# A change to a kernel

A Trainium2 kernel in raw Bass. Each change is traced through the code before it is run; then its result is given, and at the end why.

## The inputs

From the reference program:

~~~python
kernel_name = 'mk_hybrid_d2_jaxref_r8_579e51'
~~~

The reference program's inputs, by name, type and shape:

~~~text
L0_attn_a_x: float32 [2, 1024, 128]
L0_attn_a_W_in: float32 [128, 512]
L0_attn_a_conv_w: float32 [256, 1, 4]
L0_attn_a_conv_b: float32 [256]
L0_attn_a_W_dt: float32 [256, 256]
L0_attn_a_b_dt: float32 [256]
L0_attn_a_W_B: float32 [256, 64]
L0_attn_a_W_C: float32 [256, 64]
L0_attn_a_D: float32 [256]
L0_attn_a_W_out: float32 [256, 128]
L0_attn_b_Q: float32 [128, 64]
L0_attn_b_K: float32 [128, 64]
L0_attn_b_V: float32 [128, 64]
L0_attn_b_O: float32 [128, 64]
L0_ffn_wqkv: float32 [2, 128, 1536]
L0_ffn_q_scale: float32 [2, 64]
L0_ffn_k_scale: float32 [2, 64]
L0_ffn_wo: float32 [2, 512, 128]
L0_ffn_ln_g: float32 [2, 128]
L0_ffn_ln_b: float32 [2, 128]
L0_ffn_w1: float32 [2, 128, 682]
L0_ffn_b1: float32 [2, 682]
L0_ffn_w2: float32 [2, 341, 128]
L0_ffn_b2: float32 [2, 128]
L1_attn_a_Wq: float32 [128, 128]
L1_attn_a_bq: float32 [128]
L1_attn_a_Wk: float32 [128, 128]
L1_attn_a_bk: float32 [128]
L1_attn_a_Wv: float32 [128, 128]
L1_attn_a_bv: float32 [128]
L1_attn_a_Wo: float32 [128, 128]
L1_attn_a_bo: float32 [128]
L1_attn_b_Wq: float32 [16, 128, 64]
L1_attn_b_Wk: float32 [16, 128, 64]
L1_attn_b_Wv: float32 [16, 128, 64]
L1_attn_b_Wp: float32 [1024, 128]
L1_attn_b_bp: float32 [128]
L1_attn_b_rel_table: float32 [33, 16]
L1_ffn_weights: float32 [128, 128]
L1_ffn_scale: float32 [128]
L1_ffn_bias: float32 [128]
~~~

## The kernel

This version passes the check below. Parts that the changes do not touch are left out, as marked.

~~~python
from contextlib import ExitStack
import numpy as np
import concourse.bass as bass
from concourse import mybir
from concourse.alu_op_type import AluOpType as ALU
ACT = mybir.ActivationFunctionType
F32 = mybir.dt.float32
BF16 = mybir.dt.bfloat16
AX_X = mybir.AxisListType.X
ds = bass.ds
P = 128
B, S = 2, 1024
GW = 512
NG = B * S // GW
GB = S // GW
NT = B * S // P
TB = S // P
EPS = 1e-5
# ... lines 19 to 29 left out
DEPTH, HEADS, DH, WINDOW = 2, 8, 64, 64
CH = HEADS // 2
HID = 341
HC = 3
# ... lines 34 to 38 left out
RH, RD = 16, 8
REL = 16
NEAR = P + REL
# ... lines 42 to 48 left out
def build(nc, ins, out, last=99):
    ctx = ExitStack()
    with ctx:
# ... lines 52 to 59 left out
        def sb(name, shape, dt=F32):
            return ctx.enter_context(nc.sbuf_tensor(name, shape, dt))
        def sem(name):
            return ctx.enter_context(nc.semaphore(name))
        ps = ctx.enter_context(nc.psum_tensor("ps", [P, 8, GW], F32))
        bank = [ps[:, i, :] for i in range(8)]
        parts = nc.dram_tensor("parts", (6, B * P, S), BF16, kind="Internal").ap()
        bias_rows = nc.dram_tensor("bias_rows", (16, P + NEAR), F32, kind="Internal").ap()
        xT = sb("xT", [P, B, S])
        nT = sb("nT", [P, B, S])
# ... lines 70 to 75 left out
        cols = sb("cols", [P, 4])
# ... lines 77 to 79 left out
        def gate(eng, extra=0):
# ... lines 81 to 84 left out
        def group(t, g):
            return t[:, g // GB, (g % GB) * GW:(g % GB + 1) * GW]
# ... lines 87 to 130 left out
                        .then_inc(self.rstd_ready, 1)
        ln_x = Layernorm("ln", xT, nT)
# ... lines 133 to 140 stand in the diff
            sp.dma_start(identb[:, :], ins["identb"]).then_inc(const_loaded, 16)
            sp.dma_start(meanw[:, :], ins["meanw"]).then_inc(const_loaded, 16)
            sp.dma_start(headw[:, :], ins["headw"]).then_inc(const_loaded, 16)
        def load_pe(pe):
            pe.wait_ge(const_loaded, 64)
            pe.wait_ge(in_loaded, 16)
            for t in range(NT):
                mm = pe.transpose(bank[t // 4][:, (t % 4) * P:(t % 4 + 1) * P], xin[:, t, :], ident[:, :])
                if t % 4 == 3:
                    mm.then_inc(xpose_ready, 1)
# ... lines 151 to 164 stand in the diff
            ("xct", [P, HALVES, B, P]), ("uu", [P, B, INNER]), ("ee", [P, B, INNER]),
            ("dtt", [P, B, INNER]), ("dtx", [P, B, INNER]), ("bcs", [P, B, P]), ("bct", [P, 2 * B, P]),
# ... lines 167 to 169 left out
        w_dbc = wm[:, WM_DBC:WM_OUT].rearrange("p (h n) -> p h n", h=HALVES)
        w_out = wm[:, WM_OUT:WM_V].rearrange("p (h n) -> p h n", h=HALVES)
# ... lines 172 to 183 stand in the diff
        NY = NL + 3
        class Mamba:
            def sp(self, sp):
                for dst, src in ((wm[:, :], ins["wm"]), (qmat[:, :, :], ins["qmat"]), (gmask[:, :, :], ins["gmask"]),
                                 (bdt[:, :], ins["b_dt"].partition_broadcast(P))):
                    sp.dma_start(dst, src).then_inc(mw_loaded, 16)
            def pe(self, pe):
# ... lines 191 to 203 left out
                with pe.Fori(0, TB) as c:
                    pe.wait_ge(xct_ready, HALVES * (c + 1))
                    pe.wait_ge(h_done, 2 * c)
# ... lines 207 to 317 left out
            def dve(self, v):
# ... lines 319 to 333 left out
                with v.Fori(0, TB) as c:
# ... lines 335 to 356 left out
                    for i in range(1, NY - 1):
                        v.wait_ge(y_ready, NY * c + i + 1)
                        v.wait_ge(e_ready, NQ * c + i)
                        if i == 1:
                            v.wait_ge(y_used, (NY - 1) * c + 1)
                        v.tensor_tensor(tv[:, i % 3, :, :], ev[:, (i - 1) % 3, :, :],
                                        bank[i % 3][:, :].rearrange("p (b i) -> p b i", b=B), ALU.mult).then_inc(y_used, 1)
                        v.wait_ge(y_used, (NY - 1) * c + i + 1)
                        v.wait_ge(acc_done, (NY - 2) * c + i - 1)
                        v.tensor_tensor(ya[:, :, :], ya[:, :, :], tv[:, i % 3, :, :], ALU.add).then_inc(acc_done, 1)
                    v.wait_ge(e_ready, NQ * c + NQ)
                    v.tensor_tensor(hst[0:STATE, :, :], hst[0:STATE, :, :], ev[0:STATE, (NQ - 1) % 3, :, :], ALU.mult)\
                        .then_inc(h_done, 1)
                    v.wait_ge(h_done, 2 * c + 1)
                    v.wait_ge(y_ready, NY * c + NY)
                    v.tensor_tensor(hst[0:STATE, :, :], hst[0:STATE, :, :],
                                    bank[(NY - 1) % 3][0:STATE, :].rearrange("p (b i) -> p b i", b=B), ALU.add)\
                        .then_inc(h_done, 1)
                    v.wait_ge(h_done, 2 * c + 2)
                    v.wait_ge(yt_ready, c + 1)
                    for h in range(HALVES):
                        v.scalar_tensor_tensor(tv[:, h, :, 0:P], xc[:, h, :, ds(c * P, P)], conv_v[:, h, 5:6],
                                               bank[3][:, h * B * P:(h + 1) * B * P].rearrange("p (b t) -> p b t", b=B),
                                               ALU.mult, ALU.add).then_inc(out_done, 1)
                        v.wait_ge(out_done, 4 * c + 2 * h + 1)
                        v.tensor_tensor(zs[:, h, :, ds(c * P, P)], zs[:, h, :, ds(c * P, P)], tv[:, h, :, 0:P], ALU.mult)\
# ... lines 383 to 389 stand in the diff
            ("vc", [P, NT, 2, P]), ("qm", [P, 2, B * S]), ("kk", [P, B, S]), ("oT", [P, CH, B * S]),
            ("pt", [P, 3, 2, BAND]), ("rd", [P, 2, GW]), ("ab", [P, 2, 4, GW]), ("cq", [P, 2, 2, GW]),
            ("rv", [P, 2, 2, GW]), ("gl", [P, HC, GW]), ("uh", [P, HC, GW]), ("maskb", [P, 2, BAND], BF16))
# ... lines 393 to 399 left out
        class Transformer:
            def __init__(self, name):
# ... lines 402 to 404 left out
                self.preset = sem(name + "_preset")
                self.shifted = sem(name + "_shifted")
                self.wc_ready = sem(name + "_wc_ready")
                self.proj_ready = sem(name + "_proj_ready")
# ... lines 409 to 415 left out
                self.v_ready = sem(name + "_v_ready")
                self.v_copied = sem(name + "_v_copied")
                self.sim_ready = sem(name + "_sim_ready")
                self.exp_done = sem(name + "_exp_done")
                self.pv_ready = sem(name + "_pv_ready")
                self.rd_done = sem(name + "_rd_done")
                self.o_done = sem(name + "_o_done")
# ... lines 423 to 425 left out
                self.gelu_done = sem(name + "_gelu_done")
# ... lines 427 to 433 stand in the diff
                with sp.Fori(k * DEPTH, (k + 1) * DEPTH) as l:
# ... lines 435 to 437 left out
            def pool(self, p, k):
                p.memset(qm[DH:P, 0, :], 0.0).then_inc(self.preset, 1)
                p.memset(qm[0:DH, 1, :], 0.0).then_inc(self.preset, 1)
                p.wait_ge(self.preset, 5 * k + 2)
                p.memset(vc[:, :, :, :], 1.0).then_inc(self.preset, 1)
                p.wait_ge(self.preset, 5 * k + 3)
                for b in range(B):
                    p.memset(hT[DH:P, b, 0:1], 0.0).then_inc(self.preset, 1)
                p.wait_ge(self.preset, 5 * k + 5)
                with p.Fori(k * DEPTH, (k + 1) * DEPTH) as l:
                    with p.Fori(0, CH) as c:
                        n = l * CH + c
                        p.wait_ge(self.wl_loaded, 16 * l + 16)
                        p.wait_ge(self.v_ready, 4 * n)
                        p.tensor_copy(wc[:, :, :], wl_qkv[:, :, ds(c * P, P)]).then_inc(self.wc_ready, 1)
# ... lines 453 to 460 left out
            def pe(self, pe, k):
# ... lines 462 to 464 left out
                with pe.Fori(k * DEPTH, (k + 1) * DEPTH) as l:
                    with pe.Fori(0, CH) as c:
# ... lines 467 to 469 left out
                        def project(g):
                            if g == 0:
                                pe.wait_ge(self.exp_done, 16 * n)
                            for j, (w, bk) in enumerate(((1, 1), (0, 0), (3, 3), (2, 2))):
                                if g == 0 and j == 2:
                                    pe.wait_ge(self.o_done, 8 * n)
                                if g > 0:
                                    pe.wait_ge(self.ab_done, 16 * n + 4 * (g - 1) + j + 1)
                                pe.matmul(bank[bk][:, :], wc[:, w, :], group(hT, g), start=True, stop=True)\
                                    .then_inc(self.proj_ready, 1)
                        def values(g):
                            pe.wait_ge(self.v_copied, 4 * n + (g - 1 if g >= 2 else 0))
                            for t in range(4 * g, 4 * g + 4):
                                b, t0 = t // TB, (t % TB) * P
                                mm = pe.matmul(bank[6 + g % 2][:, (t % 4) * P:(t % 4 + 1) * P],
                                               hT[:, b, t0:t0 + P], wc[:, 4, :], start=True, stop=True)
                            mm.then_inc(self.v_ready, 1)
# ... lines 487 to 505 left out
                        def attend(t):
# ... lines 507 to 516 left out
                            for h in range(2):
                                first = min(w, GW - j * P)
                                mm = pe.matmul(bank[2 + 2 * h + g % 2][:, j * P:j * P + first], vc[:, t, h, :],
                                               pt[:, t % 3, h, 0:first], start=t % TB == 0, stop=j == 3,
                                               skip_group_check=True)
                                if spill:
                                    mm = pe.matmul(bank[2 + 2 * h + (g + 1) % 2][:, 0:w - first], vc[:, t, h, :],
                                                   pt[:, t % 3, h, first:w], start=True, stop=False,
                                                   skip_group_check=True)
# ... lines 526 to 571 left out
            def act(self, a, k):
                ln_x.act(a, 1 + 2 * k)
                with a.Fori(k * DEPTH, (k + 1) * DEPTH) as l:
                    with a.Fori(0, CH) as c:
# ... lines 576 to 590 left out
                        def values(g):
                            a.wait_ge(self.v_ready, 4 * n + g + 1)
                            v4 = vc[:, 4 * g:4 * g + 4, :, :].rearrange("p t h (x d) -> p t (h x) d", d=DH)
                            a.activation(v4[:, :, 0:4:3, :],
                                         bank[6 + g % 2][:, :].rearrange("p (t h d) -> p t h d", t=4, h=2),
                                         ACT.Copy).then_inc(self.v_copied, 1)
# ... lines 597 to 624 left out
                    for g in range(NG):
                        for j in range(HC):
                            a.wait_ge(self.hid_ready, 2 * HC * (NG * l + g) + j + 1)
                            a.wait_ge(self.u_done, HC * (NG * l + g - 1) + j + 1 if g else HC * NG * l)
                            a.activation(gl[:, j, :], bank[3 + j][:, :], ACT.Gelu,
                                         bias=vec[:, V_B1 + HC + j:V_B1 + HC + j + 1]).then_inc(self.gelu_done, 1)
# ... lines 631 to 633 left out
            def dve(self, v, k):
# ... lines 635 to 641 left out
                with v.Fori(k * DEPTH, (k + 1) * DEPTH) as l:
                    v.wait_ge(self.wl_loaded, 16 * l + 16)
                    shift()
                    with v.Fori(0, CH) as c:
# ... lines 646 to 672 left out
                        for g in range(NG):
                            v.wait_ge(self.pv_ready, 16 * n + 4 * g + 4)
                            for h in range(2):
                                num, bk = slice(h * DH, (h + 1) * DH), bank[2 + 2 * h + g % 2]
                                v.wait_ge(self.rd_done, 12 * n + 3 * g + 3)
                                v.tensor_tensor(oT[num, ds(c, 1), g * GW:(g + 1) * GW].rearrange("p a t -> p (a t)"),
                                                bk[num, :], rd[num, g % 2, :], ALU.mult).then_inc(self.o_done, 1)
                    for g in range(NG):
                        v.wait_ge(self.wo_ready, NG * l + g + 1)
                        v.tensor_tensor(group(nT, g), group(nT, g), bank[g][:, :], ALU.add).then_inc(self.wo_added, 1)
# ... lines 683 to 686 left out
                    for g in range(NG):
                        for j in range(HC):
# ... lines 689 to 691 left out
                            v.scalar_tensor_tensor(uh[:, j, :], bank[j][:, :], vec[:, V_B1 + j:V_B1 + j + 1],
                                                   gl[:, j, :], ALU.add, ALU.mult).then_inc(self.u_done, 1)
                        v.wait_ge(self.out_ready, NG * l + g + 1)
                        v.scalar_tensor_tensor(group(nT, g), bank[6 + g % 2][:, :], vec[:, V_B2:V_B2 + 1],
# ... lines 696 to 702 stand in the diff
            eng.wait_ge(stage_done, 4 * l + 4 * (g.n + 1))
        def end_layers(eng):
            gates[eng.engine].n += DEPTH
# ... lines 706 to 724 stand in the diff
                self.bmf = None if not bias else self.oT[:, 0:2, :].rearrange("p a t -> p (a t)")[
                    :, 0:2 * npairs * NEAR].rearrange("p (h q) -> p h q", q=NEAR)
                self.call = LN_CALLS[name]
                self.before = 1 if bias else 0
                self.loaded = sem(name + "_loaded")
                self.tab_loaded = sem(name + "_tab_loaded") if bias else None
                self.vrow_set = sem(name + "_vrow_set") if bias else None
                self.vrow_stored = sem(name + "_vrow_stored") if bias else None
                self.bmf_loaded = sem(name + "_bmf_loaded") if bias else None
                self.preset = sem(name + "_preset")
# ... lines 735 to 741 stand in the diff
                self.v_copied = per_pass["v_copied"]
                self.max_done = sem(name + "_max_done")
                self.row_ready = sem(name + "_row_ready")
# ... lines 745 to 758 stand in the diff
                    for h in range(self.nh):
                        for half in range(GB):
                            for j in range(4 * (half + 1)):
                                out.append((unit, b, h, half, j, max(j * P, half * GW), (half + 1) * GW))
                            unit += 1
                return out
            def loop(self, eng):
                return eng.Fori(0, self.np) if self.np > 1 else ExitStack()
            def sp(self, sp):
                name = self.name
                for dst, src in ((self.w[:, :, :], "w"), (self.wp[:, :, :], "wp"), (self.bp[:, :], "bp")):
                    sp.dma_start(dst, ins[name + "_" + src]).then_inc(self.loaded, 16)
                sp.dma_start(self.cmask[:, :, :], ins["cmask"]).then_inc(self.loaded, 16)
                if self.bias:
                    sp.dma_start(self.tab[:, :], ins[name + "_tab"]).then_inc(self.tab_loaded, 16)
                    sp.wait_ge(self.vrow_set, 3)
                    sp.dma_start(bias_rows, self.vrow[:, :]).then_inc(self.vrow_stored, 16)
                    sp.wait_ge(self.vrow_stored, 16)
                    for h in range(2 * self.np):
                        src = bass.AP(bias_rows.tensor, h * (P + NEAR), [[1, P], [1, NEAR]])
                        sp.dma_start(self.bmf[:, h, :], src).then_inc(self.bmf_loaded, 16)
                with self.loop(sp) as c:
# ... lines 781 to 824 stand in the diff
                with self.loop(pe) as c:
                    n = 0 if self.np == 1 else c
                    m = n + self.before
# ... lines 828 to 853 stand in the diff
                        w = (i + 1) * P
                        for a in range(0, w, GW):
                            e = min(w, a + GW)
                            pe.matmul(bank[2 * (r % 3) + a // GW][:, 0:e - a], q, self.kb[:, b * S + a:b * S + e],
                                      start=True, stop=e < w, skip_group_check=True)
# ... lines 859 to 874 stand in the diff
                        mm = pe.matmul(bank[4 + unit % 4][:, q0 - half * GW:q1 - half * GW],
                                       self.vc[:, b * TB + j, h, :], self.pt[:, s % 4, 0:q1 - q0],
                                       start=j == 0, stop=j == 4 * (half + 1) - 1, skip_group_check=True)
                        mm.then_inc(self.pv_ready, 1)
                    for s, (unit, b, h, half, j, q0, q1) in enumerate(steps):
# ... lines 880 to 892 stand in the diff
                                    mm = pe.matmul(o[:, lo - q0:hi - q0], self.cmask[:, 2, :],
                                                   self.bmc[:, part, h, lo - j * P:hi - j * P], start=False,
                                                   stop=part == 1, skip_group_check=True)
# ... lines 896 to 902 left out
                pe.wait_ge(self.o_done, units * self.np)
                pe.wait_ge(self.exp_done, ns * self.np)
                for g in range(NG):
                    for c in range(self.np):
                        mm = pe.matmul(bank[g], self.wp[:, c, :], self.oT[:, c, g * GW:(g + 1) * GW],
                                       start=c == 0, stop=c == self.np - 1)
# ... lines 909 to 940 stand in the diff
                        a.wait_ge(self.pv_ready, ns * n + last[unit] + 1)
                        a.wait_ge(self.o_done, units * n + max(unit - 1, 0))
                        a.activation(self.rd[num, unit % 2, :], bank[4 + unit % 4][den, :], ACT.Ln)\
                            .then_inc(self.rd_done, 1)
                        a.wait_ge(self.rd_done, 2 * (units * n + unit) + 1)
# ... lines 946 to 948 left out
                    for s, (unit, b, h, half, j, q0, q1) in enumerate(steps):
                        a.wait_ge(self.score_ready, ns * n + s + 1)
                        a.wait_ge(self.pv_ready, ns * n + max(s - 3, 0))
                        a.activation(self.pt[:, s % 4, 0:q1 - q0], bank[s % 4][:, 0:q1 - q0], ACT.Exp,
                                     scale=self.scale).then_inc(self.exp_done, 1)
# ... lines 954 to 958 left out
            def dve(self, v):
                nh, steps = self.nh, self.steps()
                units, ns, nr = B * nh * GB, len(self.steps()), B * nh * TB
                last = {}
                for s, st in enumerate(steps):
                    last[st[0]] = s
                ln_x.dve(v, self.call)
# ... lines 966 to 972 stand in the diff
                    v.tensor_copy(self.bm[:, 0, :, :], self.bmf[:, :, :]).then_inc(self.bm_ready, 1)
                    v.wait_ge(self.bm_ready, 1)
                    v.tensor_tensor(self.bm[:, 1, :, :], self.bmf[:, :, :], self.bm[:, 0, :, :], ALU.subtract)\
                        .then_inc(self.bm_ready, 1)
                    v.wait_ge(self.bm_ready, 2)
                with self.loop(v) as c:
                    n = 0 if self.np == 1 else c
                    m = n + self.before
# ... lines 981 to 986 stand in the diff
                        v.tensor_reduce(self.mx[:, r:r + 1], ps[:, 2 * (r % 3):2 * (r % 3) + 2, :]
                                        .rearrange("p a b -> p (a b)")[:, 0:(i + 1) * P], AX_X, ALU.max)\
                            .then_inc(self.max_done, 1)
# ... lines 990 to 995 stand in the diff
                        v.wait_ge(self.rd_done, 2 * (units * n + unit) + 2)
                        dst = self.oT[num, ds(c, 1) if self.np > 1 else slice(0, 1), (b * GB + half) * GW:(b * GB + half + 1) * GW]
                        v.tensor_tensor(dst.rearrange("p a t -> p (a t)"), bank[4 + unit % 4][num, :],
                                        self.rd[num, unit % 2, :], ALU.mult).then_inc(self.o_done, 1)
# ... lines 1000 to 1013 stand in the diff
                sp.dma_start(self.w[:, :], ins["sl_w"]).then_inc(self.loaded, 16)
                sp.dma_start(self.vec[:, :], ins["sl_v"]).then_inc(self.loaded, 16)
            def pe(self, pe, k):
# ... lines 1017 to 1019 left out
                for g in range(NG):
                    pe.matmul(bank[g], self.w[:, :], group(nT, g), start=True, stop=True).then_inc(self.ready, 1)
# ... lines 1022 to 1025 left out
            def dve(self, v, k):
# ... lines 1027 to 1029 left out
                v.tensor_scalar(self.w[:, :], self.w[:, :], -1.0, None, ALU.add).then_inc(self.signed, 1)
                ln_x.dve(v, self.call(k))
                for g in range(NG):
                    v.wait_ge(self.ready, NG * k + g + 1)
                    v.tensor_scalar(self.t[:, g, :], bank[g], self.vec[:, 0:1], self.vec[:, 1:2], ALU.mult, ALU.add)\
                        .then_inc(self.scaled, 1)
                    v.wait_ge(self.scaled, NG * k + g + 1)
# ... lines 1037 to 1043 stand in the diff
        class Rope:
            NU = B * RH // 4
            NS = GB * TB
# ... lines 1047 to 1133 left out
            def pool(self, p):
# ... lines 1135 to 1150 left out
                def values(u, par):
                    p.wait_ge(self.v_ready, B * TB)
                    p.tensor_copy(self.vc[:, par, :, :, 0:8], self.vall[:, ds(u, 1), :, :]
                                  .rearrange("p a j (h d) -> p (a j) h d", d=8)).then_inc(self.vc_ready, 1)
# ... lines 1155 to 1162 left out
            def pe(self, pe):
# ... lines 1164 to 1181 left out
                def row(u, par, k):
                    h, i, half = k // (TB * GB), k // GB % TB, k % GB
                    if k == 0:
                        pe.wait_ge(self.unit_loaded[par], 8 * 13 * (u - par + 2))
                    pe.wait_ge(self.max_done, self.NROW * u + max(k - 1, 0))
                    pe.matmul(bank[4 + k % 2], self.qs[:, par, h, i * P:(i + 1) * P],
                              self.ks[:, par, h, half * GW:(half + 1) * GW], start=True, stop=True)\
                        .then_inc(self.row_ready, 1)
# ... lines 1190 to 1197 left out
                def step(u, par, more):
                    pe.wait_ge(self.maxima_loaded, 16 * (u + 1))
                    pe.wait_ge(self.vc_ready, u + 1)
                    def attend(s):
# ... lines 1202 to 1205 left out
                        for h in range(4):
                            mm = pe.matmul(bank[6][32 * h:32 * h + 32, :], self.vc[:, par, j, h, :],
                                           self.pt[:, (2 * s + h // 2) % 4, h % 2, :], start=j == 0, stop=j == TB - 1,
                                           skip_group_check=True)
# ... lines 1210 to 1299 left out
            def dve(self, v):
# ... lines 1301 to 1330 left out
                def rows(u, k0, k1):
# ... lines 1332 to 1384 left out
        def _(sp):
# ... lines 1386 to 1398 left out
        def _(eng):
# ... lines 1400 to 1406 left out
        def _(eng):
# ... lines 1408 to 1413 left out
        def _(eng):
# ... lines 1415 to 1421 left out
        def _(eng):
# ... lines 1423 to 1465 left out
def rope_tables():
# ... lines 1467 to 1470 left out
    rows = lambda a: np.tile(np.repeat(a, 2, axis=1).T, (RH, 1))
# ... lines 1472 to 1479 left out
def pack(a):
# ... lines 1481 to 1503 left out
    bq, bk = f("L1_attn_a_bq"), f("L1_attn_a_bk")
# ... lines 1505 to 1529 left out
~~~

## The check

Each version is built for the chip and then run in the instruction-level simulator with its race detector on. The run must end, and the outputs must be finite and agree with the reference within bounds. A version can fail by a data race, a semaphore race, a deadlock, NaN or inf, wrong values, a read of memory that it has not written, or a refusal by the build. The simulator fills memory that was never written with NaN and refuses most reads of bytes that still belong to an earlier tile. The race detector takes semaphore waits and drains, with what follows from them, as order. Queue order serves between TensorE's matmuls and transposes, except in the row-tile case below; on another engine it does not order a compute instruction's write after an earlier compute instruction's read, whatever the distance. It also counts as data races, when nothing orders them, two engines on one PSUM bank and 32-partition quadrant, reads included; two matmuls from different row tiles of one tiling mode into one bank and quadrant; and two Pool instructions in which different Q7 cores both read or both write the same 16 partitions, the cores being counted from each operand's start partition. A wait on an engine's compute instruction covers its earlier compute instructions. Most reads of SBUF or PSUM bytes last written under another tensor's name are refused, padding included.

## Change 1, to the kernel above

~~~diff
--- before.py
+++ after.py
@@ -133,8 +133,7 @@
         LN_CALLS = {"mamba": 0, "t1": 1, "ca": 2, "t2": 3, "ra": 4, "s1": 5, "cm": 6, "s2": 7}
         xin, = scope(("xin", [P, NT, P]))
         in_loaded, const_loaded = sem("in_loaded"), sem("const_loaded")
-        cols_set = sem("cols_set")
-        xpose_ready, xpose_used = sem("xpose_ready"), sem("xpose_used")
+        xpose_ready = sem("xpose_ready")
         def load_sp(sp):
             sp.dma_start(ident[:, :], ins["ident"]).then_inc(const_loaded, 16)
             sp.dma_start(xin[:, :, :], ins["x"].rearrange("b (t p) f -> p (b t) f", p=P)).then_inc(in_loaded, 16)
@@ -151,14 +150,14 @@
         def load_dve(v):
             for g in range(NG):
                 v.wait_ge(xpose_ready, g + 1)
-                v.tensor_copy(group(xT, g), bank[g][:, :]).then_inc(xpose_used, 1)
+                v.tensor_copy(group(xT, g), bank[g][:, :])
         def load_act(a):
             a.preload_act_table_set(LN_EXP)
         def load_pool(p):
-            p.memset(cols[:, 0:1], EPS).then_inc(cols_set, 1)
-            p.memset(cols[:, 1:2], 2.0 ** -60).then_inc(cols_set, 1)
-            p.memset(cols[:, 3:4], 0.0).then_inc(cols_set, 1)
-            p.memset(cols[:, 2:3], 15.0 * float(np.log(2.0))).then_inc(cols_set, 1)
+            p.memset(cols[:, 0:1], EPS)
+            p.memset(cols[:, 1:2], 2.0 ** -60)
+            p.memset(cols[:, 3:4], 0.0)
+            p.memset(cols[:, 2:3], 15.0 * float(np.log(2.0)))
         (zs, xi, xc, wm, qmat, gmask, bdt, xct, uu, ee, dtt, dtx, bcs, bct, gt, gm, ev, xv, tv, hst, ya) = scope(
             ("zs", [P, HALVES, B, S]), ("xi", [P, HALVES, B, S + TAPS - 1]), ("xc", [P, HALVES, B, S]),
             ("wm", [P, WM_N]), ("qmat", [P, NL + 3, P]), ("gmask", [P, NL + 1, P]), ("bdt", [P, INNER]),
@@ -172,12 +171,12 @@
         conv_v = wm[:, WM_V:WM_N].rearrange("p (h n) -> p h n", h=HALVES)
         (mw_loaded, pads_set, in_ready, x_copied, z_copied, conv_done, silu_done, xct_ready, dbc_ready,
          u_ready, sp_done, bcs_ready, dt_ready, dtx_ready, bct_psum, bct_ready, g_psum, gt_ready, gm_ready,
-         q_ready, e_ready, x_ready, y_ready, y_used, acc_done, h_done, yt_ready, out_done, mo_ready, mo_added) = [
+         q_ready, e_ready, x_ready, y_ready, y_used, acc_done, h_done, yt_ready, out_done, mo_ready) = [
             sem("m_" + n) for n in (
                 "mw_loaded pads_set in_ready x_copied z_copied conv_done silu_done xct_ready dbc_ready "
                 "u_ready sp_done bcs_ready dt_ready dtx_ready bct_psum bct_ready g_psum gt_ready gm_ready "
                 "q_ready e_ready x_ready y_ready y_used acc_done h_done yt_ready out_done mo_ready "
-                "mo_added").split()]
+                "").split()]
         QSTEPS = [Q_IN] + list(range(NL)) + [Q_END, Q_ALL]
         NQ = len(QSTEPS)
         NX = NL + 1
@@ -383,7 +382,7 @@
                             .then_inc(out_done, 1)
                 for g in range(NG):
                     v.wait_ge(mo_ready, g + 1)
-                    v.tensor_tensor(group(xT, g), group(xT, g), bank[g][:, :], ALU.add).then_inc(mo_added, 1)
+                    v.tensor_tensor(group(xT, g), group(xT, g), bank[g][:, :], ALU.add)
         mamba = Mamba()
         (rot, wl, wc, hT, vc, qm, kk, oT, pt, rd, ab, cq, rv, gl, uh, maskb) = scope(
             ("rot", [P, 4, S]), ("wl", [P, WL_N]), ("wc", [P, 5, P]), ("hT", [P, B, S + 1]),
@@ -427,7 +426,6 @@
                 self.u_done = sem(name + "_u_done")
                 self.out_ready = sem(name + "_out_ready")
                 self.out_added = sem(name + "_out_added")
-                self.summed = sem(name + "_summed")
             def sp(self, sp, g0, k):
                 sp.dma_start(rot[:, :, :], ins["rot"]).then_inc(self.tab_loaded, 16)
                 sp.dma_start(maskb[:, :, :], ins["maskb"]).then_inc(self.tab_loaded, 16)
@@ -696,7 +694,7 @@
                                                group(nT, g), ALU.add, ALU.add).then_inc(self.out_added, 1)
                     layer_gate(v, l - k * DEPTH)
                 end_layers(v)
-                v.tensor_tensor(xT[:, :, :], xT[:, :, :], nT[:, :, :], ALU.add).then_inc(self.summed, 1)
+                v.tensor_tensor(xT[:, :, :], xT[:, :, :], nT[:, :, :], ALU.add)
         def layer_gate(eng, l):
             g = gates[eng.engine]
             eng.drain().then_inc(stage_done, 1)
@@ -706,19 +704,19 @@
         tf = Transformer("tf")
         scale7 = float(DH) ** -0.5
         per_pass = {k: sem("c_" + k) for k in (
-            "v_ready v_copied proj_ready mt_psum mt_ready mneg_loaded negm_ready half_ready").split()}
+            "v_ready v_copied proj_ready mt_psum mt_ready negm_ready").split()}
         class Causal:
             def __init__(self, name, npairs, nh, scale, bias):
                 self.name, self.np, self.nh, self.scale, self.bias = name, npairs, nh, scale, bias
                 (self.kk, self.qm, self.kb, self.qb, self.vc, self.oT, self.w, self.wc, self.wp, self.pt,
-                 self.rd, self.mneg, self.mx, self.negm, self.mt, self.cmask, self.ones, self.bm,
+                 self.rd, self.mx, self.negm, self.mt, self.cmask, self.bm,
                  self.vrow, self.tab, self.bp, self.bmc) = scope(*[(name + "_" + k[0],) + k[1:] for k in (
-                     ("kk", [P, B * S]), ("qm", [P, nh, B * S]), ("kb", [P, B * S], BF16),
+                     ("kk", [P, nh, B * S]), ("qm", [P, nh, B * S]), ("kb", [P, B * S], BF16),
                      ("qb", [P, nh, B * S], BF16), ("vc", [P, NT, 2, P]), ("oT", [P, npairs, B * S]),
                      ("w", [P, 3, npairs * P]), ("wc", [P, 3, P]), ("wp", [P, npairs, P]), ("pt", [P, 4, GW]),
-                     ("rd", [P, 2, GW]), ("mneg", [P, B * nh * TB, P], BF16), ("mx", [P, B * nh * TB]),
-                     ("negm", [P, B * nh * TB], BF16), ("mt", [P, P], BF16), ("cmask", [P, 3, P], BF16),
-                     ("ones", [P, P], BF16), ("bm", [P, 2, 2 * npairs, NEAR], BF16),
+                     ("rd", [P, 2, GW]), ("mx", [P, B * nh * TB]),
+                     ("negm", [P, B * nh * TB], BF16), ("mt", [P, P]), ("cmask", [P, 3, P], BF16),
+                     ("bm", [P, 2, 2 * npairs, NEAR], BF16),
                      ("vrow", [2 * npairs, P + NEAR]),
                      ("tab", [2 * npairs, REL + 1]), ("bp", [P, 1]),
                      ("bmc", [P, 2, 2, NEAR], BF16))])
@@ -735,7 +733,8 @@
                 self.v_ready = per_pass["v_ready"]
                 self.wc_ready = sem(name + "_wc_ready") if npairs > 1 else None
                 self.evacuated = sem(name + "_evacuated")
-                self.half_ready = per_pass["half_ready"]
+                self.half0 = sem(name + "_half0")
+                self.half1 = sem(name + "_half1")
                 self.exp_done = sem(name + "_exp_done")
                 self.o_done = sem(name + "_o_done")
                 self.proj_ready = per_pass["proj_ready"]
@@ -745,14 +744,15 @@
                 self.negm_ready = per_pass["negm_ready"]
                 self.mt_psum = per_pass["mt_psum"]
                 self.mt_ready = per_pass["mt_ready"]
-                self.mneg_loaded = per_pass["mneg_loaded"]
+                self.mneg_loaded = sem(name + "_mneg_loaded")
                 self.pv_ready = sem(name + "_pv_ready")
                 self.score_ready = sem(name + "_score_ready")
                 self.out_ready = sem(name + "_out_ready")
                 self.rd_done = sem(name + "_rd_done")
                 self.bm_ready = sem(name + "_bm_ready") if bias else None
                 self.bmc_ready = sem(name + "_bmc_ready") if bias else None
-                self.added = sem(name + "_added")
+                self.rows = [slice(h * DH, (h + 1) * DH) for h in range(nh)]
+                self.extra = [slice((1 - h) * DH, (1 - h) * DH + 1) for h in range(nh)]
             def steps(self):
                 out, unit = [], 0
                 for b in range(B):
@@ -781,44 +781,48 @@
                     n = 0 if self.np == 1 else c
                     m = n + self.before
                     sp.wait_ge(self.mt_ready, m + 1)
-                    k = B * self.nh * TB
-                    sp.dma_start(self.mneg[0:1, :, :], self.mt[0:k, :]).then_inc(self.mneg_loaded, 16)
+                    for h in range(self.nh):
+                        for b in range(B):
+                            k = (b * self.nh + h) * TB
+                            sp.dma_start(self.qm[self.extra[h], h, b * S:(b + 1) * S].rearrange("p (i t) -> p i t", t=P),
+                                         self.mt[k:k + TB, :]).then_inc(self.mneg_loaded, 16)
             def pool(self, p):
                 nh = self.nh
-                p.memset(self.ones[:, :], 1.0).then_inc(self.preset, 1)
-                p.memset(self.mneg[:, :, :], 0.0).then_inc(self.preset, 1)
+                for t in (self.qm, self.kk, self.qb, self.kb):
+                    p.memset(t[tuple(slice(None) for _ in t.shape)], 0.0).then_inc(self.preset, 1)
                 p.memset(self.vc[:, :, :, :], 1.0).then_inc(self.preset, 1)
-                p.wait_ge(self.preset, 3)
+                p.wait_ge(self.preset, 5)
                 if self.bias:
                     p.memset(self.vrow[:, 0:P - 1], -1e29).then_inc(self.vrow_set, 1)
                     p.wait_ge(self.vrow_set, 1)
                     p.memset(self.vrow[:, P - 1 + REL:P + NEAR], 0.0).then_inc(self.vrow_set, 1)
-                if self.nh == 2:
-                    if self.bias:
-                        p.wait_ge(self.vrow_set, 3)
-                    p.memset(self.qm[DH:P, 0, :], 0.0).then_inc(self.preset, 1)
-                    p.memset(self.qm[0:DH, 1, :], 0.0).then_inc(self.preset, 1)
-                    p.wait_ge(self.preset, 5)
-                else:
-                    p.memset(self.oT[DH:P, 0, :], 0.0).then_inc(self.preset, 1)
-                    p.wait_ge(self.preset, 4)
+                    p.wait_ge(self.vrow_set, 2)
+                for h in range(nh):
+                    p.memset(self.kk[self.extra[h], h, :], 1.0).then_inc(self.preset, 1)
+                    p.wait_ge(self.preset, 6 + h)
+                if nh == 1:
+                    p.memset(self.oT[:, :, :], 0.0).then_inc(self.preset, 1)
                 with self.loop(p) as c:
                     n = 0 if self.np == 1 else c
                     m = n + self.before
-                    ne = NG * (self.nh + 1)
                     p.wait_ge(self.v_ready, 4 * m)
                     if self.np > 1:
                         p.wait_ge(self.loaded, 64)
                         p.tensor_copy(self.wc[:, :, :], self.w[:, :, ds(c * P, P)]).then_inc(self.wc_ready, 1)
-                    for b in range(B):
-                        p.wait_ge(self.evacuated, ne * n + (b + 1) * ne // B)
-                        cols_ = slice(b * S, (b + 1) * S)
-                        p.tensor_tensor(self.qb[:, :, cols_], self.qm[:, :, cols_],
-                                        cols[:, 3:4].unsqueeze(2).to_broadcast([P, nh, S]), ALU.add).then_inc(self.half_ready, 1)
-                        p.tensor_copy(self.kb[:, cols_], self.kk[:, cols_]).then_inc(self.half_ready, 1)
+                    for g in range(GB, NG):
+                        p.wait_ge(self.evacuated, 2 * nh * (NG * n + g + 1))
+                        for h in range(nh):
+                            r, cols_ = self.rows[h], slice(g * GW, (g + 1) * GW)
+                            if h:
+                                p.wait_ge(self.half1, 2 * nh * (GB * n + g - GB) + 2 * h)
+                            elif g > GB:
+                                p.wait_ge(self.half1, 2 * nh * (GB * n + g - GB))
+                            zero = cols[r, 3:4].to_broadcast([DH, GW])
+                            p.tensor_tensor(self.qb[r, h, cols_], self.qm[r, h, cols_], zero, ALU.add).then_inc(self.half1, 1)
+                            p.tensor_tensor(self.kb[r, cols_], self.kk[r, h, cols_], zero, ALU.add).then_inc(self.half1, 1)
             def pe(self, pe):
                 nh, steps = self.nh, self.steps()
-                units, ns, nr, ne = B * nh * GB, len(self.steps()), B * nh * TB, NG * (self.nh + 1)
+                units, ns, nr, ne = B * nh * GB, len(self.steps()), B * nh * TB, 2 * NG * self.nh
                 ln_x.pe(pe, self.call)
                 pe.wait_ge(self.loaded, 64)
                 pe.wait_ge(ln_x.normed, NG * (self.call + 1))
@@ -828,26 +832,19 @@
                     wc = self.wc if self.np > 1 else self.w
                     if self.np > 1:
                         pe.wait_ge(self.wc_ready, n + 1)
-                    for g in range(NG):
-                        if g >= 2:
-                            pe.wait_ge(self.evacuated, ne * n + (nh + 1) * (g - 1))
-                        elif g == 0:
-                            pe.wait_ge(self.exp_done, ns * n)
-                            pe.wait_ge(self.o_done, units * n)
-                        for k in range(2):
-                            pe.matmul(bank[2 * (g % 2) + k], wc[:, k, :], group(nT, g), start=True, stop=True)\
-                                .then_inc(self.proj_ready, 1)
-                        pe.wait_ge(self.v_copied, 4 * m + (g - 1 if g >= 2 else 0))
+                    def project(g, k, bk):
+                        pe.matmul(bank[bk], wc[:, k, :], group(nT, g), start=True, stop=True)\
+                            .then_inc(self.proj_ready, 1)
+                    def values(g, bk):
                         for t in range(4 * g, 4 * g + 4):
-                            mm = pe.matmul(bank[6 + g % 2][:, (t % 4) * P:(t % 4 + 1) * P],
+                            mm = pe.matmul(bank[bk][:, (t % 4) * P:(t % 4 + 1) * P],
                                            nT[:, t // TB, (t % TB) * P:(t % TB + 1) * P], wc[:, 2, :],
                                            start=True, stop=True)
                         mm.then_inc(self.v_ready, 1)
-                    pe.wait_ge(self.evacuated, ne * (n + 1))
-                    for r in range(nr):
+                    def row(r):
                         b, h, i = r // (nh * TB), r // TB % nh, r % TB
-                        if h == 0 and i == 0:
-                            pe.wait_ge(self.half_ready, 4 * m + 2 * (b + 1))
+                        if h == 0 and i % 4 == 0:
+                            pe.wait_ge((self.half0, self.half1)[b], 2 * nh * (GB * n + i // 4 + 1))
                         if r >= 3:
                             pe.wait_ge(self.max_done, nr * n + r - 2)
                         q = self.qb[:, h, b * S + i * P:b * S + (i + 1) * P]
@@ -859,16 +856,44 @@
                         o = (w - P) % GW
                         pe.matmul(bank[2 * (r % 3) + (w - P) // GW][:, o:o + P], identb[:, :], self.cmask[:, 0, :],
                                   start=False, stop=True, skip_group_check=True).then_inc(self.row_ready, 1)
-                    pe.wait_ge(self.v_copied, 4 * m + 4)
+                    pe.wait_ge(self.exp_done, ns * n)
+                    for g in range(GB):
+                        for k in range(2):
+                            project(g, k, 2 * g + k)
+                    pe.wait_ge(self.o_done, units * n)
+                    values(0, 6)
+                    values(1, 7)
+                    for r in range(nr):
+                        if r == 2:
+                            pe.wait_ge(self.v_copied, 4 * m + 1)
+                            project(2, 0, 6)
+                        if r == 4:
+                            pe.wait_ge(self.v_copied, 4 * m + 2)
+                            project(2, 1, 7)
+                        if r == 5:
+                            pe.wait_ge(self.evacuated, ne * n + 5 * nh)
+                            project(3, 0, 6)
+                        if r == 6:
+                            pe.wait_ge(self.evacuated, ne * n + 6 * nh)
+                            project(3, 1, 7)
+                        if r == nr // 2:
+                            pe.wait_ge(self.evacuated, ne * n + 8 * nh)
+                            values(2, 6)
+                        if r == 1:
+                            pe.wait_ge(self.evacuated, ne * n + 4 * nh)
+                        row(r)
                     pe.wait_ge(self.negm_ready, m + 1)
                     pe.transpose(bank[7][0:nr, 0:P // 2].bitcast(BF16), self.negm[:, :], identb[:, :])\
                         .then_inc(self.mt_psum, 1)
-                    pe.wait_ge(self.mneg_loaded, 16 * m + 16)
+                    values(3, 5)
+                    pe.wait_ge(self.preset, 5 + nh)
+                    pe.wait_ge(self.mneg_loaded, 16 * B * nh * (n + 1))
                     if self.bias:
                         pe.wait_ge(self.bmc_ready, n + 1)
                     def attend(s):
                         unit, b, h, half, j, q0, q1 = steps[s]
                         pe.wait_ge(self.exp_done, ns * n + s + 1)
+                        pe.wait_ge(self.v_copied, 4 * m + 4)
                         if j == 0:
                             pe.wait_ge(self.o_done, units * n + max(unit - 3, 0))
                             pe.wait_ge(self.mt_ready, m + 1)
@@ -880,13 +905,10 @@
                         if s >= 4:
                             pe.wait_ge(self.exp_done, ns * n + s - 3)
                         o = bank[s % 4]
-                        pe.matmul(o[:, 0:q1 - q0], self.kk[:, b * S + j * P:b * S + (j + 1) * P],
-                                  self.qm[:, h, b * S + q0:b * S + q1], start=True, stop=False, skip_group_check=True)
-                        mm = pe.matmul(o[:, 0:q1 - q0], self.ones[:, :],
-                                       self.mneg[:, (b * nh + h) * TB + q0 // P:(b * nh + h) * TB + q1 // P, :],
-                                       start=False, stop=q0 >= j * P + NEAR,
+                        lo, hi = max(q0, j * P), min(q1, j * P + (NEAR if self.bias else P))
+                        mm = pe.matmul(o[:, 0:q1 - q0], self.kk[:, h, b * S + j * P:b * S + (j + 1) * P],
+                                       self.qm[:, h, b * S + q0:b * S + q1], start=True, stop=lo >= hi,
                                        skip_group_check=True)
-                        lo, hi = max(q0, j * P), min(q1, j * P + (NEAR if self.bias else P))
                         if lo < hi:
                             if self.bias:
                                 for part in range(2):
@@ -909,32 +931,42 @@
                     mm.then_inc(self.out_ready, 1)
             def act(self, a):
                 nh, steps = self.nh, self.steps()
-                units, ns, nr, ne = B * nh * GB, len(self.steps()), B * nh * TB, NG * (self.nh + 1)
+                units, ns, nr, ne = B * nh * GB, len(self.steps()), B * nh * TB, 2 * NG * self.nh
                 last = {}
                 for s, st in enumerate(steps):
                     last[st[0]] = s
                 ln_x.act(a, self.call)
-                a.wait_ge(self.preset, 5 if nh == 2 else 4)
+                a.wait_ge(self.preset, 2)
                 with self.loop(a) as c:
                     n = 0 if self.np == 1 else c
                     m = n + self.before
-                    for g in range(NG):
+                    def evacuate(g):
                         cols_ = slice(g * GW, (g + 1) * GW)
-                        a.wait_ge(self.proj_ready, 2 * (NG * m + g) + 1)
-                        a.wait_ge(self.half_ready, 4 * m)
-                        for h in range(nh):
-                            r = slice(h * DH, (h + 1) * DH) if nh == 2 else slice(0, P)
-                            a.activation(self.qm[r, h, cols_], bank[2 * (g % 2)][r, :], ACT.Copy)\
-                                .then_inc(self.evacuated, 1)
-                        a.wait_ge(self.proj_ready, 2 * (NG * m + g) + 2)
-                        a.activation(self.kk[:, cols_], bank[2 * (g % 2) + 1], ACT.Copy).then_inc(self.evacuated, 1)
+                        a.wait_ge((self.half0, self.half1)[g // GB], 2 * nh * GB * n)
+                        for k, dst in enumerate((self.qm, self.kk)):
+                            a.wait_ge(self.proj_ready, 2 * (NG * m + g) + 1 + k)
+                            for h in range(nh):
+                                bk = 2 * g + k if g < GB else 6 + k
+                                a.activation(dst[self.rows[h], h, cols_], bank[bk][self.rows[h], :], ACT.Copy)\
+                                    .then_inc(self.evacuated, 1)
+                    def values(g, bk):
                         a.wait_ge(self.v_ready, NG * m + g + 1)
                         v4 = self.vc[:, 4 * g:4 * g + 4, :, :].rearrange("p t h (x d) -> p t (h x) d", d=DH)
-                        a.activation(v4[:, :, 0:4:3, :], bank[6 + g % 2].rearrange("p (t h d) -> p t h d", t=4, h=2),
+                        a.activation(v4[:, :, 0:4:3, :], bank[bk].rearrange("p (t h d) -> p t h d", t=4, h=2),
                                      ACT.Copy).then_inc(self.v_copied, 1)
+                    for g in range(GB):
+                        evacuate(g)
+                    a.wait_ge(self.preset, 5)
+                    for g in range(GB):
+                        values(g, 6 + g)
+                    for g in range(GB, NG):
+                        evacuate(g)
+                    values(2, 6)
                     a.wait_ge(self.mt_psum, m + 1)
+                    a.wait_ge(self.mneg_loaded, 16 * B * nh * n)
                     a.activation(self.mt[0:nr, :], bank[7][0:nr, 0:P // 2].bitcast(BF16), ACT.Copy)\
                         .then_inc(self.mt_ready, 1)
+                    values(3, 5)
                     def inverse(unit):
                         h = unit // GB % nh
                         num, den = slice(h * DH, (h + 1) * DH), slice((1 - h) * DH, (2 - h) * DH)
@@ -966,7 +998,7 @@
                 v.wait_ge(self.loaded, 64)
                 if self.bias:
                     v.wait_ge(self.tab_loaded, 16)
-                    v.wait_ge(self.vrow_set, 1)
+                    v.wait_ge(self.vrow_set, 2)
                     v.tensor_scalar(self.vrow[:, P - 1:P - 1 + REL], self.tab[:, 0:REL], self.tab[:, REL:REL + 1],
                                     1.0 / self.scale, ALU.subtract, ALU.mult).then_inc(self.vrow_set, 1)
                     v.wait_ge(self.bmf_loaded, 16 * 2 * self.np)
@@ -981,6 +1013,13 @@
                     if self.bias:
                         v.wait_ge(self.score_ready, ns * n)
                         v.tensor_copy(self.bmc[:, :, :, :], self.bm[:, :, ds(2 * c, 2), :]).then_inc(self.bmc_ready, 1)
+                    v.wait_ge(self.preset, 5)
+                    for g in range(GB):
+                        v.wait_ge(self.evacuated, 2 * nh * (NG * n + g + 1))
+                        for h in range(nh):
+                            r, cols_ = self.rows[h], slice(g * GW, (g + 1) * GW)
+                            v.tensor_copy(self.qb[r, h, cols_], self.qm[r, h, cols_]).then_inc(self.half0, 1)
+                            v.tensor_copy(self.kb[r, cols_], self.kk[r, h, cols_]).then_inc(self.half0, 1)
                     for r in range(nr):
                         i = r % TB
                         v.wait_ge(self.row_ready, nr * n + r + 1)
@@ -990,6 +1029,8 @@
                     v.wait_ge(self.max_done, nr * (n + 1))
                     v.wait_ge(self.mt_psum, m)
                     v.tensor_scalar(self.negm[:, :], self.mx[:, :], -1.0, None, ALU.mult).then_inc(self.negm_ready, 1)
+                    if nh == 1:
+                        v.wait_ge(self.preset, 7)
                     for unit in range(units):
                         b, h, half = unit // (nh * GB), unit // GB % nh, unit % GB
                         num = slice(h * DH, (h + 1) * DH)
@@ -1000,14 +1041,14 @@
                 for g in range(NG):
                     v.wait_ge(self.out_ready, g + 1)
                     v.scalar_tensor_tensor(group(xT, g), bank[g], self.bp[:, 0:1], group(xT, g),
-                                           ALU.add, ALU.add).then_inc(self.added, 1)
+                                           ALU.add, ALU.add)
         class SignLinear:
             def __init__(self, name):
                 self.w, self.vec, self.t = scope((name + "_w", [P, P]), (name + "_vec", [P, 2]),
                                                  (name + "_t", [P, NG, GW]))
                 self.loaded, self.signed = sem(name + "_loaded"), sem(name + "_signed")
                 self.ready, self.scaled = sem(name + "_ready"), sem(name + "_scaled")
-                self.clipped, self.added = sem(name + "_clipped"), sem(name + "_added")
+                self.clipped = sem(name + "_clipped")
             def call(self, k):
                 return 5 + 2 * k
             def sp(self, sp, k):
@@ -1037,7 +1078,7 @@
                     v.tensor_scalar(self.t[:, g, :], self.t[:, g, :], MAX_VAL, -MAX_VAL, ALU.min, ALU.max)\
                         .then_inc(self.clipped, 1)
                     v.wait_ge(self.clipped, NG * k + g + 1)
-                    v.tensor_tensor(group(xT, g), group(xT, g), self.t[:, g, :], ALU.add).then_inc(self.added, 1)
+                    v.tensor_tensor(group(xT, g), group(xT, g), self.t[:, g, :], ALU.add)
         single = Causal("ca", 1, 1, 1.0, False)
         multi = Causal("cm", 8, 2, scale7, True)
         linear = SignLinear("sl")
~~~

### Trace

1. The diff, in order.
 - `cols_set`, `xpose_used`, `mo_added`, `summed` and both `added` go, with their increments.
 - `per_pass` loses `mneg_loaded` and `half_ready`. Each Causal gets its own `mneg_loaded`, `half0` and `half1`.
 - `mneg` and `ones` go; `kk` becomes `[P, nh, B*S]` and `mt` F32.
 - SP: four or two DMAs put rows of `mt` into one partition of `qm` per head.
 - Pool: memsets of whole tensors, a row of ones in `kk`, casts for groups 2 and 3 only.
 - PE: projections and values are spread among the rows, with new banks; the score is one matmul.
 - ACT: `evacuate`, `values` and `mt` in a new order.
 - DVE: casts for groups 0 and 1, `vrow_set` 2, `preset` 7 for one head.

2. Does a removed semaphore leave a waiter or break the unpack? `mo_added` leaves both the target list and the string; `split()` ignores the empty literal, giving 30 names and 30 targets. No printed wait names the others. The producers of `cols` and `xT` are ordered to later stages by gates, whose body is left out; `layer_gate` shows the drain form.

3. Space. For `cm`, `kk` grows by 2048*4 = 8192 bytes, `mneg` frees 32*128*2 = 8192, `ones` frees 256 and `mt` adds 256: zero net. For `ca`, `kk` is unchanged and 4096 bytes go.

4. Score algebra. `extra[h]` is partition 64 for head 0 and 0 for head 1. `kk[extra, h]` holds 1.0 and `qm[extra, h]` holds the negated maximum, so the contraction adds -max. Other rows opposite the head are zero by memset. With nh = 1 only rows 0:64 are evacuated where 0:128 were before. Does a head lose data? The output uses `num` 0:64 and the old code zeroed `oT[DH:P]`; `v4` also splits off 64 columns per head, so the head is 64 wide as laid out. Row r of `mt` is (b*nh+h)*TB+i, and the DMA takes `k = (b * self.nh + h) * TB`, eight rows, into columns b*S + i*P + t. The order agrees.

5. Presets. Pool increments: qm 1, kk 2, qb 3, kb 4, vc 5, ones rows 6 (and 7 for nh = 2), `oT` 7 for nh = 1. ACT writes `qm`/`kk` after 2 and `vc` after 5. DVE casts after 5. PE reads the ones row after `5 + nh`, that is 6 or 7. DVE writes `oT` after 7 when nh = 1, and PE reads `oT` through `o_done`. All bytes of `qm`, `kk`, `qb` and `kb` are therefore written under their own names first.

6. Pool cores. `kk[64:65]` starts at 64, so core 0 serves a partition that core 4 wrote in the whole memsets. `p.wait_ge(self.preset, 5)` precedes it, and `6 + h` follows each. In the loop, head 1 at partition 64 runs on cores 0-3 where the `wc` copy used 4-7: the `evacuated` wait reaches back through PE's `wc_ready`. Group 2, head 1 waits `half1` 2 and group 3, head 0 waits 4, then 6 (nh = 2, n = 0). The next `wc` copy waits `v_ready` 4m, after PE's `values(3, 5)`, which follows row waits on all of `half1`. The Trainium skill's page on the GPSIMD engine asks for such a wait where a Pool instruction reads partitions that a different core wrote in the preceding one.

7. PSUM, n = 0, nh = 2. Projections g = 0, 1 fill banks 0-3, values fill 6 and 7. Row 0 writes bank 0 after `half0` 4, which follows evacuation of group 0. Row 1 writes bank 2 after `evacuated` 8 = 4nh, so bank 3 is free too. Row 2 uses bank 4. Project(2,0) enters bank 6 after `v_copied` 1, project(2,1) enters 7 after 2. At r = 5 bank 6 is reused after 10 = 5nh (group 2's qm), at r = 6 bank 7 after 12. At r = 16, `evacuated` 16 frees 6 for `values(2, 6)`. The transpose into 7 follows the same wait. `values(3, 5)` follows `negm_ready`, so DVE has read all maxima, bank 5 included. Per the Trainium skill's PSUM page collisions go by bank and quadrant; each handover here has a wait.

8. Attend banks 4-7. Could unit 1 write bank 5 while ACT reads values(3)? `a.wait_ge(self.v_copied, 4 * m + 4)` has its PE counterpart in `attend`, which closes it and bank 6 too. Bank 7 is closed by `mt_ready`. Scores enter 0-3 after `negm_ready`. On the next pass `exp_done` ns*n precedes projections into 0-3, and `o_done` units*n precedes 6 and 7 and later bank 4.

9. Casts. Rows with b = 0 wait `half0` 4 at i = 0 and 8 at i = 4; b = 1 waits `half1` alike. Columns of `kb` up to (i+1)*P lie in the halves counted. Both heads are counted before head 0, so head 1 needs no wait. The first b = 1 row is 16, when all projections are out, so Pool can proceed.

10. Reuse over passes. ACT overwrites `qm`/`kk` of pass n+1 after `proj_ready`, which PE issues after all pass n matmuls, and after `half0`/`half1` 2*nh*GB*n, covering the casts' reads. DVE and Pool overwrite `qb`/`kb` after that evacuation. `mt` is rewritten after `mneg_loaded` 16*B*nh*n. The DMA writes `qm[extra]` after `mt_ready`, behind PE's transpose and so behind the old scores.

11. DMA count. Four transfers add 64 per pass and PE waits the full 64*(n+1); the next four are issued only after a later transpose, so none can fill the count early. Both sides are F32, legal for SP, and [1,8,128] against [8,128] has the form of the old transfer. ACT's `mt` write is bf16 PSUM to F32 SBUF.

12. Deadlock. ACT order is evac 0, 1, values 0, 1, evac 2, 3, values 2, mt, values 3. PE issues each before any wait on its result: project(2,1) at r = 4 before 6nh at r = 6, values 2 at the middle, values 3 before `mneg_loaded`. DVE casts both halves before reductions; PE has already issued groups 0 and 1. `vrow_set`: Pool 2, DVE 3, SP waits 3. No cycle.

13. Stop flags. `lo >= hi` stops the lone matmul; otherwise mask matmuls follow, their plain branch left out. With bias, q0 = jP+128 gives hi = jP+144, so the mask is added.

14. The riskiest access is `values(3, 5)` in a bank the rows used and unit 1 takes next; `negm_ready` and `v_copied` 4m+4 close it. The new waits cover every traced handover, so the version should pass; the residual risk is in the left-out gates.

Verdict before the run: it passes the check (chance of passing: 83 in 100).

### Result

The version passed the check.

## Why change 1 passed

A near version failed with a data race:

~~~text
PsumBankConflict: PSUM bank conflict (core 0): PE WRITE(ps) and the earlier Activation READ(ps) both use PSUM bank 2, partitions 0-31, and nothing orders them: the earlier instruction is Activation instruction #634 and engine PE is only synchronized with Activation instructions through #633.
Prior Instruction I-4960 : ACT Activation wait:S[c_proj_ready]>=3 out=[dt.float32@ca_qm_88_set+512:[[2048, 64], [1, 512]]] in=[dt.float32@ps_set+1024:[[4096, 64], [1, 512]], 0, 1, 0] func=ActivationFunctionType.Copy  update:S[ca_evacuated]++1
[cut]
~~~

From that version to this one:

~~~diff
--- before.py
+++ after.py
@@ -880,4 +880,6 @@
                             pe.wait_ge(self.evacuated, ne * n + 8 * nh)
                             values(2, 6)
+                        if r == 1:
+                            pe.wait_ge(self.evacuated, ne * n + 4 * nh)
                         row(r)
                     pe.wait_ge(self.negm_ready, m + 1)
@@ -997,5 +999,5 @@
                 if self.bias:
                     v.wait_ge(self.tab_loaded, 16)
-                    v.wait_ge(self.vrow_set, 1)
+                    v.wait_ge(self.vrow_set, 2)
                     v.tensor_scalar(self.vrow[:, P - 1:P - 1 + REL], self.tab[:, 0:REL], self.tab[:, REL:REL + 1],
                                     1.0 / self.scale, ALU.subtract, ALU.mult).then_inc(self.vrow_set, 1)
~~~

The tight spot is the start of the row loop. Only four projections, in banks 0 to 3, precede it, and ACT may still be copying them out. Row 0's wait on `half0` covers group 0 alone: for `ca` (one head) it asks for 2 casts, made after `evacuated` 2. Row 1 writes bank 2, the bank of group 1's `qm` projection, whose copy raises `evacuated` to 3.

The line that holds it is `pe.wait_ge(self.evacuated, ne * n + 4 * nh)` under `if r == 1`: 4 for `ca`, 8 for the first `cm` pass, so banks 2 and 3 are both read out.

The near version lacks that line. The other differing line, DVE's `vrow_set` wait, runs only under `if self.bias:`, and the message names `ca`, which is built without bias. The message names Activation instruction #634, waiting `S[c_proj_ready]>=3` and reading `ps_set+1024`, which is bank 2, against a PE write. PE was synchronized only through #633, likely group 0's `kk` copy. The PE instruction is cut off; likely it is row 1's matmul.

The deciding rule comes from the check and the message: two engines on one PSUM bank and quadrant need an order. The Trainium skill's PSUM page says such an overlap raises `PSUM_COLLISION` on trn2; no chip run is shown.

The trace in hindsight. The forecast was right. Step 7 decided it: "Row 1 writes bank 2 after `evacuated` 8 = 4nh" is the handover the near version lost, though step 14 ranks `values(3, 5)` as the riskiest access instead.

Step 2, "30 names and 30 targets", is false: 9 + 10 + 10 gives 29 of each, so the unpack still matches.

Step 7 gives wrong counts for `v_copied`: with two heads and n = 0 the instance is `cm`, where `before` is 1 and m is 1, so the waits `4 * m + 1` and `4 * m + 2` ask for 5 and 6, not 1 and 2. `ca` has raised the shared semaphore to 4 by then, so the handovers still hold.

Step 8 quotes "`a.wait_ge(self.v_copied, 4 * m + 4)`", which is not in the printed code. The only such line printed for this version is PE's, `pe.wait_ge(self.v_copied, 4 * m + 4)` in `attend`, and it does close the doubt.

Step 2 on the gates and step 13 on the plain mask branch rested on left-out lines; the pass settles both for the simulator.

To carry over. When projections are interleaved with row matmuls that reuse their PSUM banks, check for each row's first write that a wait covers the last read of that very bank. A wait on casts of an earlier group does not cover a later group's copies.
